# A change to a kernel

A Trainium2 kernel in raw Bass. Each change is traced through the code before it is run; then its result is given, and at the end why.

## The inputs

From the reference program:

~~~python
kernel_name = 'mk_vit_tower_d2_tok_img768_r4_bd6747'
~~~

The reference program's inputs, by name, type and shape:

~~~text
x: float32 [16, 3, 96, 96]
L0_tok_ln_gamma: float32 [3840]
L0_tok_ln_beta: float32 [3840]
L0_tok_W: float32 [192, 3840]
L0_tok_b: float32 [192]
L0_attn_Wqkv: float32 [576, 192]
L0_attn_Wproj: float32 [192, 192]
L0_attn_bproj: float32 [192]
L0_attn_s_q: float32 []
L0_attn_s_k: float32 []
L0_attn_s_v: float32 []
L0_attn_s_attn: float32 []
L0_attn_s_after: float32 []
L0_ffn_router_w: float32 [192, 8]
L0_ffn_router_b: float32 [8]
L0_ffn_w1: float32 [8, 192, 512]
L0_ffn_w2: float32 [8, 192, 512]
L0_ffn_w3: float32 [8, 512, 192]
L1_attn_ln1_w: float32 [192]
L1_attn_ln1_b: float32 [192]
L1_attn_ln2_w: float32 [192]
L1_attn_ln2_b: float32 [192]
L1_attn_in_proj_w: float32 [902, 192]
L1_attn_conv_w: float32 [512, 4]
L1_attn_conv_b: float32 [512]
L1_attn_dt_bias: float32 [6]
L1_attn_A_log: float32 [6]
L1_attn_D_skip: float32 [6]
L1_attn_ssm_norm_w: float32 [384]
L1_attn_out_proj_w: float32 [192, 384]
L1_attn_fc1_w: float32 [768, 192]
L1_attn_fc2_w: float32 [192, 384]
L1_ffn_router_w: float32 [8, 192]
L1_ffn_Wg: float32 [8, 768, 192]
L1_ffn_Wu: float32 [8, 768, 192]
L1_ffn_Wd: float32 [8, 192, 768]
~~~

## The kernel

This version passes the check below. Parts that the changes do not touch are left out, as marked.

~~~python
from contextlib import ExitStack
import numpy as np
import concourse.bass as bass
from concourse import mybir
ALU = mybir.AluOpType
ACT = mybir.ActivationFunctionType
F32 = mybir.dt.float32
BF16 = mybir.dt.bfloat16
I32 = mybir.dt.int32
U32 = mybir.dt.uint32
AX = mybir.AxisListType
P = 128
IMGS, CH, SIDE, PATCH = 16, 3, 96, 16
GRID = SIDE // PATCH
NTOK = GRID * GRID
T = IMGS * NTOK
TT = (T + P - 1) // P
TPAD = TT * P
LAST = T - (TT - 1) * P
D, DH, DM = 192, 96, 2
HB = IMGS // 2 * NTOK
WIN = GRID + 1
NWIN = IMGS * WIN * WIN
NCH = CH * 2 * 4
NALL = NCH + CH * 2
RING = 12
KTOK = PATCH * PATCH * CH * 5
PAIRS = IMGS // 2
HEADS, HD = 12, 16
HH = HEADS // 2
QLO, QHI, AHI = -4.0, 3.0, 7.0
MAGIC = 12582912.0
EPS = 1e-5
E = 8
SSH, SSD, SSN = 6, 64, 64
DI = SSH * SSD
DC = 4
HP = DI // P
SEG = NTOK + DC - 1
M1_TILES = (T + E * (P - 1)) // P
M2_TILES = (2 * T + E * (P - 1)) // P
M1_H, M2_H = 512, 768
WARM_START, WARM_SCORES, WARM_SORTED, WARM_NORM = 20, 6, 9, 12
TILE_BANK = (4, 5, 6, 7, 1)
SUMS = 8
N_CONST = 28
W2 = 2 * HH * NTOK
SEGW = SSH * NTOK
def token_sums(eng, first, src, row, tot, step):
    w = src.rearrange("p y (r x) -> p (y r) x", x=WIN)
    step(eng.tensor_tensor(row.rearrange("p y r x -> p (y r) x"), w[:, :, 0:GRID], w[:, :, 1:WIN], ALU.add))
    r = row.rearrange("p y (b r) x -> p y b (r x)", r=WIN)
    t = tot[:, 0:T].rearrange("p (b n) -> p b n", n=NTOK)
    step(eng.tensor_tensor(t, r[:, 0, :, 0:NTOK], r[:, 0, :, GRID:GRID + NTOK], ALU.add))
    step(eng.tensor_tensor(t, t, r[:, 1, :, 0:NTOK], ALU.add))
    step(eng.tensor_tensor(t, t, r[:, 1, :, GRID:GRID + NTOK], ALU.add))
    for wy in range(2):
        for xh in range(2):
            half = slice(64 * xh, 64 * xh + 64)
            c = src[half, 1 - wy].rearrange("p (b r x) -> p b r x", r=WIN, x=WIN)
            c = c[:, :, wy:wy + GRID, 1 - xh:1 - xh + GRID]
            th = tot[half, 0:T].rearrange("p (b r x) -> p b r x", r=GRID, x=GRID)
            step(eng.tensor_tensor(th, th, c, ALU.add))
def build(nc, A, out):
    with ExitStack() as ctx:
        def sb(name, shape, dt=F32, scope=ctx):
            return scope.enter_context(nc.sbuf_tensor(name, shape, dt))
        ps = ctx.enter_context(nc.psum_tensor("ps", [P, 8, 512], F32))
        def row_of(b, n, parts=P):
            return ps[0:parts, b:b + n, :].rearrange("p b n -> p (b n)")
        def two_halves(b, parts=P):
            return ps[0:parts, b:b + 2, 0:HB]
        def scratch(name, n, dt):
            return nc.dram_tensor(name, (n * P, D), dt, kind="Internal").ap()
        sorted_x = [scratch("sorted_x0", M1_TILES, F32), scratch("sorted_x1", M2_TILES, F32)]
        sorted_y = [scratch("sorted_y0", M1_TILES, BF16), scratch("sorted_y1", M2_TILES, F32)]
        ident = sb("ident", [P, P])
        identb = sb("identb", [P, P], BF16)
        ones = sb("ones", [P, P])
        onesb = sb("onesb", [P, P], BF16)
        earlier = sb("earlier", [P, P], BF16)
# ... lines 82 to 87 left out
        inv_k = sb("inv_k", [P, 1])
        eps_t = sb("eps_t", [P, 1])
        magic_t = sb("magic_t", [P, 1])
        neg_magic = sb("neg_magic", [P, 1])
        zeros = sb("zeros", [P, D])
        ones8 = sb("ones8", [P, E])
        busy = sb("busy", [P, 512], BF16)
        wqkv = sb("wqkv", [DH, DM, 3 * D])
# ... lines 96 to 113 left out
        arena = ExitStack()
# ... lines 115 to 117 left out
        w3 = [sb(f"w3_{i}", [P, M2_H // P, D]) for i in range(2)]
        h = sb("h", [P, TT, D])
        hb = sb("hb", [P, TT, D])
        xn = sb("xn", [P, TT, D])
        xt = sb("xt", [DH, DM, TPAD])
        xtp = sb("xtp", [DH, DM, IMGS, 64])
        st6 = sb("st6", [P, TT, 6])
# ... lines 125 to 142 left out
        pick = sb("pick", [P, 2, TT, E])
        slotf = sb("slotf", [P, 2, TT])
        slot = sb("slot", [P, 2, TT], I32)
        teb = sb("teb", [1, M2_TILES, E])
        tef = sb("tef", [1, M2_TILES])
        te = sb("te", [1, M2_TILES], I32)
        gsum = sb("gsum", [P, TT])
        gate = sb("gate", [P, 2, TT])
        arena = ExitStack()
# ... lines 152 to 160 left out
        tot = sb("tot", [P, 2, TPAD], scope=arena)
# ... lines 162 to 169 left out
        arena = ExitStack()
# ... lines 171 to 178 left out
        pre = sb("pre", [P, 2, W2], scope=arena)
# ... lines 180 to 184 left out
        rsc = sb("rsc", [P, 5], scope=arena)
        c_sc = sb("c_sc", [P, 4], scope=arena)
        arena.close()
        arena = ExitStack()
        xg = sb("xg", [P, M2_TILES, D], scope=arena)
        xgt = sb("xgt", [DH, DM, M2_TILES * P], scope=arena)
        sg = sb("sg", [P, 2, M2_H // 2], scope=arena)
        ht = sb("ht", [P, 2, M2_H // 2], scope=arena)
        ysb = [sb("ysb0", [P, 2, D], BF16, scope=arena), sb("ysb1", [P, 2, D], scope=arena)]
        yg = [sb("yg0", [P, 1, TT, D], BF16, scope=arena), sb("yg1", [P, 2, TT, D], scope=arena)]
        arena.close()
        arena = ExitStack()
# ... lines 197 to 217 left out
        S = {n: ctx.enter_context(nc.semaphore(n)) for n in """
            d_gam d_x0 d_x1 d_x2 d_w0 d_w1 d_w2 d_wu d_att d_ssm d_zero1 d_zero2 d_out
            d_scat1 d_scat2 d_xg0 d_xg1 d_xg2 d_xg3 d_w12a d_w12b d_w3a d_w3b d_ya d_yb d_yg
            g_const g_pad g_sq a_beta g_wout g_hb g_ssm
            v_c v_rs v_top a_cv a_dtr a_ssr v_wug v_weff v_st v_acc v_h v_bn v_mv v_xn v_xt v_qe v_ki v_vi v_pre v_clip v_oi v_ot
            v_var v_v2 v_lg v_oh v_slot v_te v_gt v_ht v_cv v_u v_one v_la g_av v_gm v_mix v_dtx v_ys v_yz
            v_x2 v_fc v_cs
            a_sq a_xp a_s12 a_std a_xt a_qf a_vf a_at a_of a_ot a_ex a_gt a_sg a_y a_cp a_z a_xs a_dt
            a_dec a_ysq a_fc
# ... lines 227 to 230 left out
        d_y = (S["d_ya"], S["d_yb"])
        MOE = (dict(n=M1_TILES, hid=M1_H, k=1, w12=A["m1_w12"], w3=A["m1_w3"], before=0),
               dict(n=M2_TILES, hid=M2_H, k=2, w12=A["m2_w12"], w3=A["m2_w3"], before=M1_TILES))
        N_ATT, N_SSM, N_FIRST = 16 * 7, 16 * 13, 10
        block = ctx.enter_context(nc.Block())
        @block.sync
        def _(sp):
            def load(dst, src, s):
                sp.dma_start(dst, src).then_inc(S[s], 16)
            load(gam[:], A["gam"], "d_gam")
            load(bet[:], A["bet"], "d_gam")
            load(wall[:, NCH:NALL, :], A["w_un"], "d_wu")
            for c in range(CH):
                load(wall[:, 8 * c:8 * c + 8, :], A["w_sh"][:, 8 * c:8 * c + 8, :], f"d_w{c}")
                load(xw[:, c], A["xw"][:, c], f"d_x{c}")
            for dst, name in ((wqkv, "wqkv"), (wproj, "wproj"), (bproj, "bproj"), (scales, "scales"),
                              (tok_b, "tok_b"), (rw[0], "rw1"), (rb1, "rb1")):
                load(dst[:], A[name], "d_att")
            for dst, name in ((rw[1], "rw2"), (inproj, "inproj"), (convw, "convw"), (convb, "convb"),
                              (dskip, "dskip"), (dtb, "dtb"), (alog, "alog"), (normw, "normw"),
                              (outproj, "outproj"), (fc1, "fc1"), (fc2, "fc2"), (ln1, "ln1"), (ln2, "ln2")):
                load(dst[:], A[name], "d_ssm")
            sp.wait_ge(S["g_const"], 1)
            for m in range(2):
                load(sorted_x[m].rearrange("(n p) d -> p n d", p=P),
                     zeros[:].unsqueeze(1).broadcast_to([P, MOE[m]["n"], D]), f"d_zero{m + 1}")
            def experts_io(m):
                r = MOE[m]
                n, hid, before = r["n"], r["hid"], r["before"]
                def expert(j):
                    return sp.value_load(te[0:1, bass.ds(j, 1)], min_val=0, max_val=E - 1)
                def up_weights(e, b):
                    sp.dma_start(w12[b][:, :, 0:2 * hid],
                                 r["w12"][bass.ds(e, 1)].rearrange("e p m n -> (e p) m n")).then_inc(d_w12[b], 16)
                def down_weights(e, b):
                    sp.dma_start(w3[b][:, 0:hid // P, :],
                                 r["w3"][bass.ds(e, 1)].rearrange("e p c n -> (e p) c n")).then_inc(d_w3[b], 16)
                sp.wait_ge(S["v_te"], m + 1)
                for b in range(2):
                    e = expert(b)
                    up_weights(e, b)
                    down_weights(e, b)
                sp.wait_ge(S[f"d_scat{m + 1}"], 16 * TT * r["k"])
                q = n // 4
                for i in range(4):
                    load(xg[:, q * i:q * i + q, :],
                         sorted_x[m].rearrange("(n p) d -> p n d", p=P)[:, q * i:q * i + q, :], f"d_xg{i}")
                with sp.Fori(1, n // 2) as i:
                    for b in range(2):
                        e = expert(i * 2 + b)
                        sp.wait_ge(S["p_gu"], i * 4 + (2 * b - 2 + 2 * before))
                        up_weights(e, b)
                        sp.wait_ge(S["p_y"], i * 2 + (b - 1 + before))
                        down_weights(e, b)
            experts_io(0)
            experts_io(1)
            for t in range(TT):
                rows = P if t < TT - 1 else LAST
                sp.wait_ge(S["v_h"], 4 * TT + 2 * t + 2)
                load(out[t * P:t * P + rows, :], h[0:rows, t, :], "d_out")
            sp.wait_ge(S["d_out"], 16 * TT)
        @block.gpsimd
        def _(pool):
            g = nc.gpsimd
            made = [0]
            def const(ins):
                made[0] += 1
                ins.then_inc(S["g_const"], 1)
                pool.wait_ge(S["g_const"], made[0])
            const(g.memset(zeros[:], 0.0))
            const(g.memset(ones[:], 1.0))
            const(g.memset(inv_k[:], 1.0 / KTOK))
            const(g.memset(eps_t[:], EPS))
# ... lines 304 to 310 left out
            assert made[0] == N_FIRST
            g.memset(xt[:, :, T:TPAD], 0.0).then_inc(S["g_pad"], 1)
            g.memset(xtp[:, :, :, NTOK:64], 0.0).then_inc(S["g_pad"], 1)
            n_sq = [0]
            def step(ins):
                n_sq[0] += 1
                ins.then_inc(S["g_sq"], 1)
                pool.wait_ge(S["g_sq"], n_sq[0])
            pool.wait_ge(S["a_sq"], 2)
            step(g.tensor_tensor(xsq[:, 0], xsq[:, 0], xsq[:, 1], ALU.add))
            pool.wait_ge(S["a_sq"], 3)
            step(g.tensor_tensor(xsq[:, 0], xsq[:, 0], xsq[:, 2], ALU.add))
            token_sums(g, 0, xsq[:, 0], row[:, 1], tot[:, 1], step)
# ... lines 324 to 347 left out
                         allow_small_or_imprecise_dtypes=True))
            const(g.iota(iota_t[:], pattern=[[1, M2_TILES], [0, E]], base=0, channel_multiplier=0,
                         allow_small_or_imprecise_dtypes=True))
            assert made[0] == N_CONST
            pool.wait_ge(S["v_h"], TT)
            g.memset(ki[:, :, :, NTOK:64], 0.0).then_inc(S["g_pad"], 1)
            g.memset(vi[:], 0.0).then_inc(S["g_pad"], 1)
            g.memset(at[:, :, W2:512], 0.0).then_inc(S["g_pad"], 1)
            g.memset(ot[:, :, T:TPAD], 0.0).then_inc(S["g_pad"], 1)
            pool.wait_ge(S["d_att"], N_ATT)
            g.tensor_tensor(hb[:], h[:], bproj[:].unsqueeze(1).broadcast_to([P, TT, D]), ALU.add)\
                .then_inc(S["g_hb"], 1)
            pool.wait_ge(S["d_ssm"], N_SSM)
            g.tensor_tensor(outproj[:], outproj[:], normw[:].unsqueeze(2).broadcast_to([P, HP, D]), ALU.mult)\
                .then_inc(S["g_wout"], 1)
            def experts_io(m):
                r = MOE[m]
                n, before = r["n"], r["before"]
                pool.wait_ge(S["v_slot"], m + 1)
                pool.wait_ge(S["v_xn"], TT * (2 if m == 0 else 6))
                pool.wait_ge(S[f"d_zero{m + 1}"], 16)
                for k in range(r["k"]):
                    for t in range(TT):
                        rows = P if t < TT - 1 else LAST
                        g.indirect_dma_start(
                            sorted_x[m], bass.IndirectOffsetOnAxis(ap=slot[0:rows, k, t:t + 1], axis=0),
                            xn[0:rows, t, :], None).then_inc(S[f"d_scat{m + 1}"], 16)
                with pool.Fori(0, n // 2) as i:
                    for b in range(2):
                        pool.wait_ge(S["a_y"], i * 2 + (b + 1 + before))
                        dst = sorted_y[m].rearrange("(n p) d -> n p d", p=P)[bass.ds(i * 2 + b, 1)]
                        g.dma_start(dst.rearrange("n p d -> (n p) d"), ysb[m][:, b, :]).then_inc(d_y[b], 16)
                for b in range(2):
                    pool.wait_ge(d_y[b], 8 * (n + before))
                for t in range(TT):
                    for k in range(r["k"]):
                        rows = P if t < TT - 1 else LAST
                        g.indirect_dma_start(
                            yg[m][0:rows, k, t, :], None, sorted_y[m],
                            bass.IndirectOffsetOnAxis(ap=slot[0:rows, k, t:t + 1], axis=0))\
                            .then_inc(S["d_yg"], 16)
            experts_io(0)
            pool.wait_ge(S["v_h"], 3 * TT)
            g.memset(xpad[:, :, :, 0:DC - 1], 0.0).then_inc(S["g_ssm"], 1)
            g.memset(xst[:, :, :, NTOK:64], 0.0).then_inc(S["g_ssm"], 1)
            g.memset(bt[:, :, NTOK:64], 0.0).then_inc(S["g_ssm"], 1)
            g.memset(yt[:, :, T:TPAD], 0.0).then_inc(S["g_ssm"], 1)
            g.memset(dtr[:, :, NTOK:64], 0.0).then_inc(S["g_ssm"], 1)
            g.memset(ssr[:, T:TPAD], 0.0).then_inc(S["g_ssm"], 1)
            pool.wait_ge(S["v_la"], 1)
            g.tensor_tensor(av[:].rearrange("p j h n -> p (j h) n"),
                            dtw[:, 1].rearrange("p j h -> p (j h)").unsqueeze(2)
                            .broadcast_to([P, PAIRS * SSH, NTOK]),
                            upto[:].unsqueeze(1).broadcast_to([P, PAIRS * SSH, NTOK]), ALU.mult)\
                .then_inc(S["g_av"], 1)
            pool.wait_ge(S["v_x2"], TT)
            g.tensor_tensor(hb[:], h[:], x2[:], ALU.add).then_inc(S["g_hb"], 1)
            experts_io(1)
        @block.scalar
        def _(act):
# ... lines 408 to 434 left out
            def deviations(i):
                for t in range(TT):
                    act.wait_ge(S["v_mv"], TT * (i - 1) + t + 1)
                    a.activation(std[:, t:t + 1], mv[:, t, 1:2], ACT.Sqrt, bias=eps_t[:])\
                        .then_inc(S["a_std"], 1)
            def transposed(i, padded=False, ln=None):
                act.wait_ge(S["p_tr"], 2 * i - 1)
                act.wait_ge(S["g_pad"], 2)
                src = row_of(0, 2, DH)[:, 0:T]
                dst = xt[:, 0, 0:T]
                if padded:
                    src = src.rearrange("p (b n) -> p b n", n=NTOK)
                    dst = xtp[:, 0, :, 0:NTOK]
                if ln is None:
                    a.copy(dst, src).then_inc(S["a_xt"], 1)
                else:
                    act.wait_ge(S["d_ssm"], N_SSM)
                    a.activation(dst, src, ACT.Identity, bias=ln[:, 1, 0:1],
                                 scale=ln[:, 0, 0:1]).then_inc(S["a_xt"], 1)
# ... lines 454 to 456 left out
            for r in range(4):
# ... lines 458 to 462 left out
                a.activation(qf[:, r, :].rearrange("p (b n) -> p b n", b=2), two_halves(4 + 2 * (r % 2), DH),
                             ACT.Identity,
                             bias=magic_t[0:DH, :], scale=rsc[0:DH, r // 2:r // 2 + 1]).then_inc(S["a_qf"], 1)
            act.wait_ge(S["g_pad"], 6)
            for j in range(PAIRS):
# ... lines 468 to 472 left out
            for q in range(4):
                act.wait_ge(S["p_av"], 2 * q + 2)
                a.activation(of[:, 2 * q:2 * q + 2, :].rearrange("p j d -> p (j d)"), ps[:, q, 0:2 * D],
                             ACT.Identity, bias=magic_t[:], scale=c_sc[:, 1:2]).then_inc(S["a_of"], 1)
            act.wait_ge(S["p_otr"], 1)
            a.copy(ot[:, 0, 0:T].rearrange("p (b n) -> p b n", n=NTOK),
                   ps[0:DH, 4, :].bitcast(BF16).rearrange("p (b n) -> p b n", n=64)[:, :, 0:NTOK])\
                .then_inc(S["a_ot"], 1)
            def experts(m):
                r = MOE[m]
                n, half, before = r["n"], r["hid"] // 2, r["before"]
                deviations(2 if m == 0 else 5)
                transposed(2 if m == 0 else 5)
                act.wait_ge(S["v_lg"], m + 1)
                s = slice(0, E) if m == 0 else slice(0, 1)
                a.activation(ex8[:, :, s], below[:, :, s], ACT.Exp).then_inc(S["a_ex"], 1)
                q = n // 4
# ... lines 490 to 493 left out
                def silu(j, s):
                    act.wait_ge(S["p_gu"], j * 2 + (s + 1 + 2 * before))
                    a.activation(sg[:, s, 0:half], ps[:, 2 * s, 0:half], ACT.Silu).then_inc(S["a_sg"], 1)
                def result(j, b, stored=None):
                    act.wait_ge(S["p_y"], j + (1 + before))
                    if stored is not None:
                        act.wait_ge(d_y[b], stored * 16 + 8 * before)
                    a.copy(ysb[m][:, b, :], ps[:, 4 + b, 0:D]).then_inc(S["a_y"], 1)
                silu(0, 0)
                silu(0, 1)
# ... lines 504 to 574 left out
        def _(dve):
            v = nc.vector
            chain = [0]
            def link(ins):
                chain[0] += 1
                ins.then_inc(S["v_c"], 1)
                dve.wait_ge(S["v_c"], chain[0])
# ... lines 582 to 598 left out
            def step(ins):
                n_st[0] += 1
                ins.then_inc(S["v_st"], 1)
                dve.wait_ge(S["v_st"], n_st[0])
# ... lines 603 to 626 left out
            v.tensor_scalar(var[:], var[:], 0.0, None, ALU.max).then_inc(S["v_var"], 1)
# ... lines 628 to 630 left out
            def embedded(t):
                dve.wait_ge(S["p_ht"], t + 1)
                link(v.scalar_tensor_tensor(out=h[:, t, :], in0=s12[:, 0, :], scalar=negmu[:, t:t + 1],
                                            in1=ps[:, TILE_BANK[t], 0:D], op0=ALU.mult, op1=ALU.add))
                v.scalar_tensor_tensor(out=h[:, t, :], in0=h[:, t, :], scalar=prstd[:, t:t + 1],
                                       in1=s12[:, 1, :], op0=ALU.mult, op1=ALU.add).then_inc(S["v_h"], 1)
            def statistics(i, t, src, between=None):
                v.bn_stats(st6[:, t, :], src[:, t, :]).then_inc(S["v_bn"], 1)
                if between is not None:
                    between()
                dve.wait_ge(S["v_bn"], TT * (i - 1) + t + 1)
                v.bn_aggr(mv[:, t, :], st6[:, t, :]).then_inc(S["v_mv"], 1)
            def layer_norm(i, tile, src, ready, base, stds):
                n_r = TT * (i - 1 if i < 3 else i - 2)
                def reciprocal(t):
                    dve.wait_ge(S["a_std"], stds + t + 1)
                    v.reciprocal(rstd[:, t:t + 1], std[:, t:t + 1]).then_inc(S["v_rs"], 1)
                def normalised(t):
                    dve.wait_ge(S["v_rs"], n_r + t + 1)
                    v.tensor_scalar(xn[:, t, :], src[:, t, :], mv[:, t, 0:1], rstd[:, t:t + 1],
                                    ALU.subtract, ALU.mult).then_inc(S["v_xn"], 1)
# ... lines 652 to 659 left out
            def transposed(i, padded=False, ln=None):
                dve.wait_ge(S["p_tr"], 2 * i)
                dve.wait_ge(S["g_pad"], 2)
                src = row_of(2, 2, DH)[:, 0:T]
                dst = xt[:, 1, 0:T]
                if padded:
                    src = src.rearrange("p (b n) -> p b n", n=NTOK)
                    dst = xtp[:, 1, :, 0:NTOK]
                if ln is None:
                    v.tensor_copy(dst, src).then_inc(S["v_xt"], 1)
                else:
                    dve.wait_ge(S["d_ssm"], N_SSM)
                    v.tensor_scalar(dst, src, ln[:, 0, 1:2], ln[:, 1, 1:2], ALU.mult, ALU.add)\
                        .then_inc(S["v_xt"], 1)
# ... lines 674 to 692 left out
            for i in range(2):
                r = slice(64 * i, 64 * i + 64)
                v.tensor_scalar(vi[r, i], vc[r], QHI, None, ALU.min).then_inc(S["v_vi"], 1)
            dve.wait_ge(S["g_pad"], 6)
            for m in range(DM):
                dve.wait_ge(S["a_qf"], m + 3)
                link(v.tensor_scalar(kc[:, m, :], qf[:, 2 + m, :], MAGIC, QLO, ALU.subtract, ALU.max))
                v.tensor_scalar(ki[:, m, :, 0:NTOK], kc[:, m, :].rearrange("p (b n) -> p b n", n=NTOK),
                                QHI, None, ALU.min).then_inc(S["v_ki"], 1)
            dve.wait_ge(S["v_cs"], 3)
            for j in range(PAIRS):
                dve.wait_ge(S["p_sc"], j + 1)
                if j >= 2:
                    dve.wait_ge(S["a_at"], j - 1)
                v.tensor_scalar(pre[:, j % 2, :], ps[:, 4 + j % 4, 0:W2], c_sc[:, 0:1], rsc[:, 3:4],
                                ALU.mult, ALU.mult).then_inc(S["v_pre"], 1)
                dve.wait_ge(S["v_pre"], j + 1)
                v.tensor_scalar(pre[:, j % 2, :], pre[:, j % 2, :], AHI, MAGIC, ALU.min, ALU.add)\
                    .then_inc(S["v_clip"], 1)
            for q in range(4):
                dve.wait_ge(S["a_of"], q + 1)
                j2 = slice(2 * q, 2 * q + 2)
                link(v.tensor_scalar(oc[:, j2], of[:, j2], MAGIC, QLO, ALU.subtract, ALU.max))
                v.tensor_scalar(oi[:, j2], oc[:, j2], QHI, None, ALU.min).then_inc(S["v_oi"], 1)
            dve.wait_ge(S["p_otr"], 2)
            v.tensor_copy(ot[:, 1, 0:T].rearrange("p (b n) -> p b n", n=NTOK),
# ... lines 719 to 721 left out
            def attended(t):
                dve.wait_ge(S["p_proj"], t + 1)
                v.scalar_tensor_tensor(out=h[:, t, :], in0=ps[:, TILE_BANK[t], 0:D], scalar=scales[:, 4:5],
                                       in1=hb[:, t, :], op0=ALU.mult, op1=ALU.add).then_inc(S["v_h"], 1)
            def experts(m, tile):
                r = MOE[m]
                n, half, before, K = r["n"], r["hid"] // 2, r["before"], r["k"]
                i_ln = 2 if m == 0 else 5
                layer_norm(i_ln, tile, h, "v_h", TT * (1 if m == 0 else 3),
                           TT + 1 if m == 0 else 3 * TT + 4)
# ... lines 732 to 749 left out
                    v.tensor_copy(ohb[:], oh[:, 0]).then_inc(S["v_oh"], 1)
# ... lines 751 to 753 left out
                    v.tensor_tensor(ohb[:], oh[:, 0], oh[:, 1], ALU.add).then_inc(S["v_oh"], 1)
# ... lines 755 to 763 left out
                link(v.tensor_reduce(tef[:, 0:n], teb[:, 0:n, :], AX.X, ALU.add))
                v.tensor_scalar(te[:, 0:n], tef[:, 0:n], float(E - 1), None, ALU.min).then_inc(S["v_te"], 1)
                link(v.tensor_tensor(base_e[:], cum_e[:], tiles_e[:], ALU.subtract))
                link(v.tensor_scalar(base_e[:], base_e[:], float(P), None, ALU.mult))
                link(v.tensor_tensor(rank_b[:], ps[:, 7, 0:TT * E].rearrange("p (t e) -> p t e", e=E),
                                     base_e[:].unsqueeze(1).broadcast_to([P, TT, E]), ALU.add))
                for k in range(K):
                    link(v.tensor_tensor(pick[:, k], rank_b[:], oh[:, k], ALU.mult))
                    link(v.tensor_reduce(slotf[:, k], pick[:, k], AX.X, ALU.add))
                v.tensor_copy(slot[:, 0:K], slotf[:, 0:K]).then_inc(S["v_slot"], 1)
                dve.wait_ge(S["a_ex"], m + 1)
                if K == 1:
# ... lines 776 to 782 left out
                for i in range(4):
                    dve.wait_ge(S["p_gt"], 8 * m + 2 * i + 2)
                    v.tensor_copy(xgt[:, 1, q * i * P:q * (i + 1) * P], ps[0:DH, 5 + 2 * (i % 2), 0:q * P])\
                        .then_inc(S["v_gt"], 1)
                def product(j, s):
                    dve.wait_ge(S["a_sg"], j * 2 + (s + 1 + 2 * before))
                    v.tensor_tensor(ht[:, s, 0:half], sg[:, s, 0:half], ps[:, 2 * s + 1, 0:half], ALU.mult)\
                        .then_inc(S["v_ht"], 1)
                with dve.Fori(0, n // 2) as i:
                    for b in range(2):
                        for s in range(2):
                            product(i * 2 + b, s)
                for t in range(TT):
                    rows = P if t < TT - 1 else LAST
                    dve.wait_ge(S["d_yg"], 16 * (TT * (1 if m else 0) + TT * K))
                    for k in range(K):
                        v.scalar_tensor_tensor(out=h[0:rows, t, :], in0=yg[m][0:rows, k, t, :],
                                               scalar=gate[0:rows, k, t:t + 1], in1=h[0:rows, t, :],
                                               op0=ALU.mult, op1=ALU.add).then_inc(S["v_h"], 1)
                        if K == 2 and k == 0:
                            dve.wait_ge(S["v_h"], 4 * TT + 2 * t + 1)
                    if m == 0:
                        dve.wait_ge(S["v_h"], 2 * TT + t + 1)
                        statistics(3, t, h)
            experts(0, attended)
            dve.wait_ge(S["a_std"], 2 * TT + 2)
            link(v.reciprocal(rstd[:], std[:]))
            link(v.tensor_tensor(var2[:], mv[:, :, 1], rstd[:], ALU.mult))
            v.tensor_tensor(var2[:], var2[:], rstd[:], ALU.mult).then_inc(S["v_v2"], 1)
            dve.wait_ge(S["a_std"], 2 * TT + 3)
            link(v.reciprocal(rstd2[:], std2[:]))
            link(v.tensor_tensor(rstd2[:], rstd2[:], rstd[:], ALU.mult))
            for dst, r in ((xn2, rstd2), (xn, rstd)):
                for t in range(TT):
                    v.tensor_scalar(dst[:, t, :], h[:, t, :], mv[:, t, 0:1], r[:, t:t + 1],
                                    ALU.subtract, ALU.mult).then_inc(S["v_xn"], 1)
            transposed(3, padded=True, ln=ln1)
            v.tensor_scalar(nega[:, 2], alog[:], 88.7, None, ALU.min).then_inc(S["v_u"], 1)
# ... lines 821 to 828 left out
            v.tensor_scalar(dtw[:, 3], dtw[:, 2], 1.0, None, ALU.add).then_inc(S["v_one"], 1)
# ... lines 830 to 846 left out
            v.tensor_scalar(dtw[:, 1], dtw[:, 1], 200.0, -1.0, ALU.min, ALU.mult).then_inc(S["v_la"], 1)
# ... lines 848 to 883 left out
                v.tensor_tensor(yt[:, r, 0:T], yt[:, r, 0:T], zs[:, r, :], ALU.mult).then_inc(S["v_yz"], 1)
            dve.wait_ge(S["a_std"], 2 * TT + 4)
            link(v.reciprocal(rstd2[:], std2[:]))
            def scanned(t):
                dve.wait_ge(S["p_out"], t + 1)
                v.scalar_tensor_tensor(out=x2[:, t, :], in0=ps[:, TILE_BANK[t], 0:D],
                                       scalar=rstd2[:, t:t + 1], in1=xn[:, t, :], op0=ALU.mult, op1=ALU.add)\
                    .then_inc(S["v_x2"], 1)
# ... lines 892 to 899 left out
            def fed_forward(t):
                dve.wait_ge(S["p_f2"], t + 1)
                v.tensor_tensor(h[:, t, :], ps[:, TILE_BANK[t], 0:D], hb[:, t, :], ALU.add)\
                    .then_inc(S["v_h"], 1)
            experts(1, fed_forward)
        @block.tensor
        def _(pe):
            mm = nc.tensor.matmul
            def keep_busy(bank, n):
                for _ in range(n):
                    mm(ps[:, bank, :], busy[:, 0:P], busy[:], start=True, stop=True)
            pe.wait_ge(S["g_const"], N_FIRST)
            keep_busy(0, WARM_START)
            def chunk(n, t):
                return mm(ps[:, TILE_BANK[t], 0:D], xp[:, n % RING, t * P:t * P + P], weff[:, n, :],
                          start=(n == 0), stop=(n == NCH - 1))
# ... lines 916 to 919 left out
                for t in range(TT):
                    ins = chunk(n, t)
                ins.then_inc(S["p_ch"], 1)
            pe.wait_ge(S["v_st"], SUMS + 2)
            pe.wait_ge(S["g_sq"], SUMS + 2)
            for t in range(TT):
                for s in range(2):
                    ins = mm(ps[:, 2, 2 * t + s:2 * t + s + 1], tot[:, s, t * P:t * P + P], inv_k[:],
                             start=True, stop=True)
            ins.then_inc(S["p_st"], 1)
            pe.wait_ge(S["v_weff"], 3 * CH)
            pe.wait_ge(S["a_xp"], NCH)
            for t in range(TT):
                for n in range(NCH - 8, NCH):
                    ins = chunk(n, t)
                ins.then_inc(S["p_ht"], 1)
                if t == 1:
                    for s in range(2):
                        pe.wait_ge(S["v_acc"], 1 if s == 0 else 5)
                        mm(ps[:, 3, s * D:s * D + D], ones[:], acc[:, s, :], start=True, stop=True)\
                            .then_inc(S["p_st"], 1)
            def transposes(i, src, count):
                for t in range(TT):
                    pe.wait_ge(S["v_xn"], count + t + 1)
                    for m in range(DM):
                        ins = nc.tensor.transpose(row_of(2 * m, 2, DH)[:, t * P:t * P + P],
                                                  src[:, t, m * DH:m * DH + DH], ident[:])
                        if t == TT - 1:
                            ins.then_inc(S["p_tr"], 1)
                    keep_busy(TILE_BANK[t % 4], 2)
                pe.wait_ge(S["a_xt"], i)
                pe.wait_ge(S["v_xt"], i)
            def windows(m, b):
                return xtp[:, m, 8 * b:8 * b + 8, 0:NTOK]
            transposes(1, xn, 0)
            pe.wait_ge(S["d_att"], N_ATT)
            for r in range(4):
                if r == 2:
# ... lines 958 to 970 left out
            def scores(j):
                if j == 0:
                    pe.wait_ge(S["a_vf"], 1)
                    keep_busy(0, WARM_SCORES)
                    pe.wait_ge(S["v_qe"], 2 * HH)
                    pe.wait_ge(S["v_ki"], 2)
                    pe.wait_ge(S["a_qf"], 4)
                if j >= 4:
                    pe.wait_ge(S["v_pre"], j - 3)
                for i in range(2):
                    for m in range(DM):
                        ins = mm(ps[64 * i:64 * i + 64, 4 + j % 4, m * HH * NTOK:(m + 1) * HH * NTOK],
                                 ki[:, m, 2 * j + i, :],
                                 qe[:, m, 2 * j + i].rearrange("p h n -> p (h n)"), start=True, stop=True)
                ins.then_inc(S["p_sc"], 1)
            def attend(j):
                if j == 0:
                    pe.wait_ge(S["v_vi"], 2)
                pe.wait_ge(S["a_at"], j + 1)
                for i in range(2):
                    for hh in range(HEADS):
                        ins = mm(ps[64 * i:64 * i + 64, j // 2, (j % 2) * D + hh * HD:(j % 2) * D + (hh + 1) * HD],
                                 at[:, j % 2, hh * NTOK:hh * NTOK + 64], vi[:, i, j, hh * HD:(hh + 1) * HD],
                                 start=True, stop=True)
                ins.then_inc(S["p_av"], 1)
            for j in range(PAIRS + 4):
                if j >= 4:
                    attend(j - 4)
                if j < PAIRS:
                    scores(j)
            for m in range(DM):
# ... lines 1002 to 1048 left out
                def up(j, b, s, wait=True):
                    if s == 0:
                        pe.wait_ge(d_w12[b], (j + (2 - b)) * 8 + 8 * before)
                    if wait:
                        pe.wait_ge(S["v_ht"], j * 2 + (s - 1 + 2 * before))
                    for g in range(2):
                        for c in range(tiles):
                            col = g * hid + (s * tiles + c) * P
                            for m in range(DM):
                                ins = mm(ps[:, 2 * s + g, c * P:c * P + P], w12[b][:, m, col:col + P],
                                         xgt[:, m, bass.ds(j * P, P)], start=(m == 0), stop=(m == 1))
                    ins.then_inc(S["p_gu"], 1)
                def down(j, b, s, wait=True):
                    pe.wait_ge(S["v_ht"], j * 2 + (s + 1 + 2 * before))
                    if s == 0:
                        pe.wait_ge(d_w3[b], (j + (2 - b)) * 8 + 8 * before)
                    if s == 0 and wait:
                        pe.wait_ge(S["a_y"], j + (before - 1))
                    for c in range(tiles):
                        ins = mm(ps[:, 4 + b, 0:D], ht[:, s, c * P:c * P + P], w3[b][:, s * tiles + c, :],
                                 start=(s == 0 and c == 0), stop=(s == 1 and c == tiles - 1))
                    if s == 1:
                        ins.then_inc(S["p_y"], 1)
# ... lines 1072 to 1133 left out
            def token_major(j):
                if j == 1:
                    pe.wait_ge(S["v_gm"], 1)
                if j >= 2:
                    pe.wait_ge(S["v_dtx"], j - 1)
                for r in range(HP):
                    ins = nc.tensor.transpose(ps[:, 6 + j % 2, r * P:r * P + P],
                                              xst[:, r, 2 * j:2 * j + 2, :].rearrange("p i n -> p (i n)"),
                                              ident[:])
                ins.then_inc(S["p_xs"], 1)
# ... lines 1144 to 1200 left out
def _halves(w):
    return w.reshape(DM, DH, -1).transpose(1, 0, 2)
def _chunks(w):
    return w.reshape(-1, P, w.shape[-1]).transpose(1, 0, 2)
def _patch_rows(w):
    n = w.shape[0]
    w = w.reshape(n, 2, 8, 2, 8, 5, CH)
    sh = np.stack([w[..., s, :] for s in (1, 3, 4, 2)])
    sh = sh.transpose(4, 3, 5, 6, 2, 0, 1)
    sh = sh.reshape(P, NCH, n)
    un = w[..., 0, :]
    un = un[:, ::-1, :, ::-1]
    un = un.transpose(3, 2, 4, 5, 1, 0).reshape(P, CH * 2, n)
    return sh, un
def _rows(w):
    return np.broadcast_to(w.reshape(1, -1), (P, w.size))
def kernel(**inputs):
# ... lines 1218 to 1241 left out
    L = "L1_attn_"
# ... lines 1243 to 1256 left out
    for name, arr in a.items():
        arrays["in_" + name] = np.ascontiguousarray(arr)
        aps[name] = nc.dram_tensor("in_" + name, arr.shape, mybir.dt.from_np(arr.dtype),
                                   kind="ExternalInput").ap()
    out = nc.dram_tensor("out_h", (T, D), F32, kind="ExternalOutput").ap()
# ... lines 1262 to 1265 left out
~~~

## The check

Each version is built for the chip and then run in the instruction-level simulator with its race detector on. The run must end, and the outputs must be finite and agree with the reference within bounds. A version can fail by a data race, a semaphore race, a deadlock, NaN or inf, wrong values, a read of memory that it has not written, or a refusal by the build. The simulator fills memory that was never written with NaN and refuses most reads of bytes that still belong to an earlier tile.

## Change 1, to the kernel above

~~~diff
--- before.py
+++ after.py
@@ -40,10 +40,10 @@
 M1_TILES = (T + E * (P - 1)) // P
 M2_TILES = (2 * T + E * (P - 1)) // P
 M1_H, M2_H = 512, 768
-WARM_START, WARM_SCORES, WARM_SORTED, WARM_NORM = 20, 6, 9, 12
+WARM_START, WARM_SCORES, WARM_SORTED, WARM_NORM = 20, 12, 9, 12
 TILE_BANK = (4, 5, 6, 7, 1)
 SUMS = 8
-N_CONST = 28
+N_CONST = 31
 W2 = 2 * HH * NTOK
 SEGW = SSH * NTOK
 def token_sums(eng, first, src, row, tot, step):
@@ -70,10 +70,12 @@
             return ps[0:parts, b:b + n, :].rearrange("p b n -> p (b n)")
         def two_halves(b, parts=P):
             return ps[0:parts, b:b + 2, 0:HB]
-        def scratch(name, n, dt):
-            return nc.dram_tensor(name, (n * P, D), dt, kind="Internal").ap()
-        sorted_x = [scratch("sorted_x0", M1_TILES, F32), scratch("sorted_x1", M2_TILES, F32)]
-        sorted_y = [scratch("sorted_y0", M1_TILES, BF16), scratch("sorted_y1", M2_TILES, F32)]
+        def scratch(name, rows, cols, dt):
+            return nc.dram_tensor(name, (rows, cols), dt, kind="Internal").ap()
+        sorted_x = [scratch("sorted_x0", M1_TILES * P, D + 1, F32),
+                    scratch("sorted_x1", M2_TILES * P, D + 1, F32)]
+        token_y = [scratch("token_y0", TPAD + P, D, BF16),
+                   scratch("token_y1", 2 * TPAD + P, D, F32)]
         ident = sb("ident", [P, P])
         identb = sb("identb", [P, P], BF16)
         ones = sb("ones", [P, P])
@@ -89,7 +91,7 @@
         eps_t = sb("eps_t", [P, 1])
         magic_t = sb("magic_t", [P, 1])
         neg_magic = sb("neg_magic", [P, 1])
-        zeros = sb("zeros", [P, D])
+        blank = sb("blank", [P, 2, D + 1])
         ones8 = sb("ones8", [P, E])
         busy = sb("busy", [P, 512], BF16)
         wqkv = sb("wqkv", [DH, DM, 3 * D])
@@ -118,7 +120,8 @@
         w3 = [sb(f"w3_{i}", [P, M2_H // P, D]) for i in range(2)]
         h = sb("h", [P, TT, D])
         hb = sb("hb", [P, TT, D])
-        xn = sb("xn", [P, TT, D])
+        xn_row = sb("xn_row", [P, TT, D + 1])
+        xn = xn_row[:, :, 0:D]
         xt = sb("xt", [DH, DM, TPAD])
         xtp = sb("xtp", [DH, DM, IMGS, 64])
         st6 = sb("st6", [P, TT, 6])
@@ -186,7 +189,8 @@
         c_sc = sb("c_sc", [P, 4], scope=arena)
         arena.close()
         arena = ExitStack()
-        xg = sb("xg", [P, M2_TILES, D], scope=arena)
+        xn_row2 = sb("xn_row2", [P, TT, D + 1], scope=arena)
+        xg = sb("xg", [P, M2_TILES, D + 1], scope=arena)
         xgt = sb("xgt", [DH, DM, M2_TILES * P], scope=arena)
         sg = sb("sg", [P, 2, M2_H // 2], scope=arena)
         ht = sb("ht", [P, 2, M2_H // 2], scope=arena)
@@ -220,7 +224,7 @@
             d_scat1 d_scat2 d_xg0 d_xg1 d_xg2 d_xg3 d_w12a d_w12b d_w3a d_w3b d_ya d_yb d_yg
             g_const g_pad g_sq a_beta g_wout g_hb g_ssm
             v_c v_rs v_top a_cv a_dtr a_ssr v_wug v_weff v_st v_acc v_h v_bn v_mv v_xn v_xt v_qe v_ki v_vi v_pre v_clip v_oi v_ot
-            v_var v_v2 v_lg v_oh v_slot v_te v_gt v_ht v_cv v_u v_one v_la g_av v_gm v_mix v_dtx v_ys v_yz
+            v_var v_v2 v_lg v_oh v_slot v_te v_gt v_ht v_cv v_u v_one a_xn2 g_id v_la g_av v_gm v_mix v_dtx v_ys v_yz
             v_x2 v_fc v_cs
             a_sq a_xp a_s12 a_std a_xt a_qf a_vf a_at a_of a_ot a_ex a_gt a_sg a_y a_cp a_z a_xs a_dt
             a_dec a_ysq a_fc
@@ -231,7 +235,7 @@
         d_y = (S["d_ya"], S["d_yb"])
         MOE = (dict(n=M1_TILES, hid=M1_H, k=1, w12=A["m1_w12"], w3=A["m1_w3"], before=0),
                dict(n=M2_TILES, hid=M2_H, k=2, w12=A["m2_w12"], w3=A["m2_w3"], before=M1_TILES))
-        N_ATT, N_SSM, N_FIRST = 16 * 7, 16 * 13, 10
+        N_ATT, N_SSM, N_FIRST = 16 * 7, 16 * 13, 13
         block = ctx.enter_context(nc.Block())
         @block.sync
         def _(sp):
@@ -250,10 +254,10 @@
                               (dskip, "dskip"), (dtb, "dtb"), (alog, "alog"), (normw, "normw"),
                               (outproj, "outproj"), (fc1, "fc1"), (fc2, "fc2"), (ln1, "ln1"), (ln2, "ln2")):
                 load(dst[:], A[name], "d_ssm")
-            sp.wait_ge(S["g_const"], 1)
+            sp.wait_ge(S["g_const"], 3)
             for m in range(2):
                 load(sorted_x[m].rearrange("(n p) d -> p n d", p=P),
-                     zeros[:].unsqueeze(1).broadcast_to([P, MOE[m]["n"], D]), f"d_zero{m + 1}")
+                     blank[:, m:m + 1, :].broadcast_to([P, MOE[m]["n"], D + 1]), f"d_zero{m + 1}")
             def experts_io(m):
                 r = MOE[m]
                 n, hid, before = r["n"], r["hid"], r["before"]
@@ -282,6 +286,12 @@
                         up_weights(e, b)
                         sp.wait_ge(S["p_y"], i * 2 + (b - 1 + before))
                         down_weights(e, b)
+                for b in range(2):
+                    sp.wait_ge(d_y[b], 8 * (n + before))
+                for k in range(r["k"]):
+                    y = token_y[m][k * TPAD:(k + 1) * TPAD, :].rearrange("(t p) d -> p t d", p=P)
+                    load(yg[m][:, k, 0:TT - 1, :], y[:, 0:TT - 1], "d_yg")
+                    load(yg[m][0:LAST, k, TT - 1, :], y[0:LAST, TT - 1], "d_yg")
             experts_io(0)
             experts_io(1)
             for t in range(TT):
@@ -297,7 +307,12 @@
                 made[0] += 1
                 ins.then_inc(S["g_const"], 1)
                 pool.wait_ge(S["g_const"], made[0])
-            const(g.memset(zeros[:], 0.0))
+            const(g.memset(blank[:], 0.0))
+            for m in range(2):
+                const(g.iota(blank[:, m, D:D + 1].bitcast(I32), pattern=[[0, 1]], base=(m + 1) * TPAD,
+                             channel_multiplier=1))
+            const(g.iota(xn_row[:, :, D:D + 1].bitcast(I32), pattern=[[P, TT], [0, 1]], base=0,
+                         channel_multiplier=1))
             const(g.memset(ones[:], 1.0))
             const(g.memset(inv_k[:], 1.0 / KTOK))
             const(g.memset(eps_t[:], EPS))
@@ -363,29 +378,28 @@
             def experts_io(m):
                 r = MOE[m]
                 n, before = r["n"], r["before"]
+                if m == 1:
+                    pool.wait_ge(S["v_h"], 4 * TT)
+                    g.iota(xn_row2[:, :, D:D + 1].bitcast(I32), pattern=[[P, TT], [0, 1]], base=TPAD,
+                           channel_multiplier=1).then_inc(S["g_id"], 1)
                 pool.wait_ge(S["v_slot"], m + 1)
                 pool.wait_ge(S["v_xn"], TT * (2 if m == 0 else 6))
                 pool.wait_ge(S[f"d_zero{m + 1}"], 16)
-                for k in range(r["k"]):
+                for k, rows_of in enumerate((xn_row, xn_row2)[0:r["k"]]):
+                    if k == 1:
+                        pool.wait_ge(S["a_xn2"], 1)
+                        pool.wait_ge(S["g_id"], 1)
                     for t in range(TT):
                         rows = P if t < TT - 1 else LAST
                         g.indirect_dma_start(
                             sorted_x[m], bass.IndirectOffsetOnAxis(ap=slot[0:rows, k, t:t + 1], axis=0),
-                            xn[0:rows, t, :], None).then_inc(S[f"d_scat{m + 1}"], 16)
-                with pool.Fori(0, n // 2) as i:
-                    for b in range(2):
-                        pool.wait_ge(S["a_y"], i * 2 + (b + 1 + before))
-                        dst = sorted_y[m].rearrange("(n p) d -> n p d", p=P)[bass.ds(i * 2 + b, 1)]
-                        g.dma_start(dst.rearrange("n p d -> (n p) d"), ysb[m][:, b, :]).then_inc(d_y[b], 16)
-                for b in range(2):
-                    pool.wait_ge(d_y[b], 8 * (n + before))
-                for t in range(TT):
-                    for k in range(r["k"]):
-                        rows = P if t < TT - 1 else LAST
-                        g.indirect_dma_start(
-                            yg[m][0:rows, k, t, :], None, sorted_y[m],
-                            bass.IndirectOffsetOnAxis(ap=slot[0:rows, k, t:t + 1], axis=0))\
-                            .then_inc(S["d_yg"], 16)
+                            rows_of[0:rows, t, :], None).then_inc(S[f"d_scat{m + 1}"], 16)
+                pool.wait_ge(S["d_xg3"], 16 * (m + 1))
+                for j in range(n):
+                    pool.wait_ge(S["a_y"], j + 1 + before)
+                    g.indirect_dma_start(
+                        token_y[m], bass.IndirectOffsetOnAxis(ap=xg[:, j, D:D + 1].bitcast(I32), axis=0),
+                        ysb[m][:, j % 2, :], None).then_inc(d_y[j % 2], 16)
             experts_io(0)
             pool.wait_ge(S["v_h"], 3 * TT)
             g.memset(xpad[:, :, :, 0:DC - 1], 0.0).then_inc(S["g_ssm"], 1)
@@ -483,6 +497,9 @@
                 n, half, before = r["n"], r["hid"] // 2, r["before"]
                 deviations(2 if m == 0 else 5)
                 transposed(2 if m == 0 else 5)
+                if m == 1:
+                    act.wait_ge(S["v_xn"], 6 * TT)
+                    a.copy(xn_row2[:, :, 0:D], xn[:]).then_inc(S["a_xn2"], 1)
                 act.wait_ge(S["v_lg"], m + 1)
                 s = slice(0, E) if m == 0 else slice(0, 1)
                 a.activation(ex8[:, :, s], below[:, :, s], ACT.Exp).then_inc(S["a_ex"], 1)
@@ -704,7 +721,7 @@
                 dve.wait_ge(S["p_sc"], j + 1)
                 if j >= 2:
                     dve.wait_ge(S["a_at"], j - 1)
-                v.tensor_scalar(pre[:, j % 2, :], ps[:, 4 + j % 4, 0:W2], c_sc[:, 0:1], rsc[:, 3:4],
+                v.tensor_scalar(pre[:, j % 2, :], ps[:, 4 + j % 3, 0:W2], c_sc[:, 0:1], rsc[:, 3:4],
                                 ALU.mult, ALU.mult).then_inc(S["v_pre"], 1)
                 dve.wait_ge(S["v_pre"], j + 1)
                 v.tensor_scalar(pre[:, j % 2, :], pre[:, j % 2, :], AHI, MAGIC, ALU.min, ALU.add)\
@@ -794,7 +811,7 @@
                             product(i * 2 + b, s)
                 for t in range(TT):
                     rows = P if t < TT - 1 else LAST
-                    dve.wait_ge(S["d_yg"], 16 * (TT * (1 if m else 0) + TT * K))
+                    dve.wait_ge(S["d_yg"], 16 * (2 if m == 0 else 6))
                     for k in range(K):
                         v.scalar_tensor_tensor(out=h[0:rows, t, :], in0=yg[m][0:rows, k, t, :],
                                                scalar=gate[0:rows, k, t:t + 1], in1=h[0:rows, t, :],
@@ -920,13 +937,6 @@
                 for t in range(TT):
                     ins = chunk(n, t)
                 ins.then_inc(S["p_ch"], 1)
-            pe.wait_ge(S["v_st"], SUMS + 2)
-            pe.wait_ge(S["g_sq"], SUMS + 2)
-            for t in range(TT):
-                for s in range(2):
-                    ins = mm(ps[:, 2, 2 * t + s:2 * t + s + 1], tot[:, s, t * P:t * P + P], inv_k[:],
-                             start=True, stop=True)
-            ins.then_inc(S["p_st"], 1)
             pe.wait_ge(S["v_weff"], 3 * CH)
             pe.wait_ge(S["a_xp"], NCH)
             for t in range(TT):
@@ -934,6 +944,13 @@
                     ins = chunk(n, t)
                 ins.then_inc(S["p_ht"], 1)
                 if t == 1:
+                    pe.wait_ge(S["v_st"], SUMS + 2)
+                    pe.wait_ge(S["g_sq"], SUMS + 2)
+                    for u in range(TT):
+                        for s in range(2):
+                            ins = mm(ps[:, 2, 2 * u + s:2 * u + s + 1], tot[:, s, u * P:u * P + P], inv_k[:],
+                                     start=True, stop=True)
+                    ins.then_inc(S["p_st"], 1)
                     for s in range(2):
                         pe.wait_ge(S["v_acc"], 1 if s == 0 else 5)
                         mm(ps[:, 3, s * D:s * D + D], ones[:], acc[:, s, :], start=True, stop=True)\
@@ -975,11 +992,11 @@
                     pe.wait_ge(S["v_qe"], 2 * HH)
                     pe.wait_ge(S["v_ki"], 2)
                     pe.wait_ge(S["a_qf"], 4)
-                if j >= 4:
-                    pe.wait_ge(S["v_pre"], j - 3)
+                if j >= 3:
+                    pe.wait_ge(S["v_pre"], j - 2)
                 for i in range(2):
                     for m in range(DM):
-                        ins = mm(ps[64 * i:64 * i + 64, 4 + j % 4, m * HH * NTOK:(m + 1) * HH * NTOK],
+                        ins = mm(ps[64 * i:64 * i + 64, 4 + j % 3, m * HH * NTOK:(m + 1) * HH * NTOK],
                                  ki[:, m, 2 * j + i, :],
                                  qe[:, m, 2 * j + i].rearrange("p h n -> p (h n)"), start=True, stop=True)
                 ins.then_inc(S["p_sc"], 1)
@@ -993,9 +1010,10 @@
                                  at[:, j % 2, hh * NTOK:hh * NTOK + 64], vi[:, i, j, hh * HD:(hh + 1) * HD],
                                  start=True, stop=True)
                 ins.then_inc(S["p_av"], 1)
-            for j in range(PAIRS + 4):
-                if j >= 4:
-                    attend(j - 4)
+            for j in range(PAIRS + 3):
+                if j >= 3:
+                    keep_busy(7, 5 if j == 3 else 1)
+                    attend(j - 3)
                 if j < PAIRS:
                     scores(j)
             for m in range(DM):
~~~

### Trace

1. The hunks in order.
- Constants: WARM_SCORES becomes 12 and N_CONST 31.
- DRAM: `sorted_x` rows widen to D + 1. `sorted_y` gives way to `token_y` (768 and 1408 rows).
- SBUF: `zeros` becomes `blank` [P,2,193]. `xn` becomes a view of `xn_row`. `xn_row2` joins the expert arena and `xg` widens.
- Semaphores `a_xn2` and `g_id` are new; N_FIRST is 13.
- sync: the fill reads `blank` after g_const 3. `yg` loads from `token_y` go on d_yg.
- gpsimd: id iotas; scatters of D + 1 columns; a static loop that scatters `ysb` by ids from `xg`; the gathers go.
- scalar: a copy into `xn_row2`.
- vector: `pre` reads bank 4 + j % 3; the d_yg counts change.
- tensor: the sums matmuls move behind t == 1; scores use three banks; `keep_busy(7, ...)` is added; attend lags by 3.

2. Constants. T = 576, TT = 5, TPAD = 640, LAST = 64, M1_TILES = 1592 // 128 = 12, M2_TILES = 2168 // 128 = 16. One memset is replaced by a memset and three iotas, so 10 becomes 13 and 28 becomes 31. `sp.wait_ge(S["g_const"], 3)` covers the memset and both `blank` iotas, because `const` waits after each instruction. The counts agree.

3. Are the ids legal and in range? `xn_row` holds t*128 + p, at most 639. `xn_row2` adds 640, at most 1279. `blank` holds 640 + p or 1280 + p, ending at 767 and 1407, the last rows of `token_y`. All are int32 bits in 4-byte columns, moved by DMAs without a cast. `normalised` writes through `xn`, columns 0:D, so the id column survives. Other uses of `xn` and `xg` partly lie in lines left out.

4. Does `xn_row2` overwrite live arena bytes? The iota waits `v_h` 4*TT = 20, when embedded, attended, the first experts and fed_forward have each given 5; the printed SSM and feed-forward chain ends in those adds. The copy waits v_xn 30, the last normalisation. The copy writes columns 0:D and the iota column D, so they are disjoint. The k = 1 scatter waits on `a_xn2` and `g_id`. The occupants of the arena in the omitted lines cannot be listed in full, but nothing printed conflicts.
The growth is 776 bytes for `blank`, 20 for `xn_row` and 3924 in the arena; the total cannot be formed.

5. Is `xg` complete when its ids are read? The pool waits only d_xg3 of the four load counts. It also waits `a_y` j + 1 + before. A first a_y follows ACT's `result`, PE's down, and DVE's `product`, which stands after all four `xgt` copies with their `p_gt` waits. PE's own d_xg waits before those transposes are in lines left out. No missing order is shown here.

6. Buffer reuse of `ysb`. Tile j uses slot j % 2 and semaphore d_y[j % 2]; each gets n / 2 increments of 16, or 8n. For m = 0 the totals are 96 each, and after m = 1 224 = 8*(16 + 12). `result` waits `d_y[b]` before a slot is rewritten, so each semaphore has one transfer in flight. sync waits both totals before it reads `token_y`.

7. Are the `yg` loads whole? For k the view has 640 rows: t = 0..3 with 128 partitions, then 64 rows of t = 4. Two loads give 32; four more give 96 in all. DVE waits 16*2 and 16*6. Every real token has a slot whose id names its row, so each row that is read was written. This closes.

8. Three score banks. j = 0, 1, 2 take 4, 5, 6; j = 3 returns to 4 and waits v_pre 1, whose instruction was the read of bank 4. At j = 7, bank 5 waits v_pre 5, the read by j = 4. attend(0) at trip 3 needs a_at 1, which comes from scores(0), already issued. pre(2) needs a_at 1, likewise. At trip 10 attend(7) needs a_at 8, after every score. No cycle appears.
Bank 7: its last printed reader is `two_halves(6)` in qf, and scores(0) waited a_qf 4 before the first `keep_busy(7, 5)`. `attended` reads it only after the later projection.

9. The moved sums. The p_st order is still sums, then two acc. They now follow the waits for v_weff 3*CH and a_xp NCH and two p_ht. Could DVE or ACT wait p_st before it finishes v_weff or a_xp? The lines between DVE's `step` and `v_var`, and ACT's opening, are left out, so no cycle is established. Bank 2 is outside TILE_BANK; `tot` must live until p_st, and the embedding needs its statistics first.

10. What orders successive output scatters against each other? The pool issues
`g.indirect_dma_start(token_y[m], ... xg[:, j, D:D + 1] ...).then_inc(d_y[j % 2], 16)`
after `pool.wait_ge(S["a_y"], j + 1 + before)`. For j = 0 it waits a_y 1, then for j = 1 a_y 2. The second `result` writes the other slot, so no reuse wait in it concerns tile 0's transfer. No printed wait puts d_ya of tile 0 before the issue of tile 1.

11. Do the two write the same bytes? A padding row in partition p of any tile keeps `blank`'s id, 640 + p. Within one DMA these are unique, but the id does not depend on j. For m = 0 there are 12 tiles and only 576 tokens, so at most four tiles hold a real token in partition 127. At least eight tiles send partition 127 to row 767. Among twelve tiles no eight can be pairwise non-adjacent, so some pair j, j + 1 writes row 767 whatever the routing.

12. Does the shared queue order them? The Trainium skill's DMA page says that two DMAs through one engine are not ordered in their writes, and that the completion semaphore is the order available. The wait two tiles later, through slot reuse, orders j with j + 2 but not j with j + 1. This is an unordered write after write in DRAM. The old code had no such pair: `bass.ds(i * 2 + b, 1)` gave every tile its own block, and the scatters into `sorted_x` go to distinct slots.
No load reads rows 640..767, since sync reads t rows below TPAD, so the values would remain right. The conflict itself does not depend on that.

13. Weighing. Constants, banks, counts and ids close; the moved sums rest partly on omitted lines. The standing fault is the shared padding rows of `token_y`, certain to be written by adjacent, unordered scatters. It harms no number, so a detector that does not follow the rows of an indirect write, or that takes one queue as ordered, would let it through. The forecast is a data race in DRAM, met first in the first expert layer, with a pass the main alternative.

Verdict before the run: it fails with a data race (chance of passing: 45 in 100).

### Result

The version failed with a data race.

~~~text
RaceCondition: Single-core race (core 0)
WRITE(token_y0) without proper synchronization with prior op WRITE(token_y0) that updates d_ya to 16, but this WRITE only waited on d_ya >= 0. Both are SDMA packets (numbered per (queue, engine) ring, over the whole run, in the order their producers registered them): prior is packet #5 on SWDGE queue 0 (qPoolDynamic) engine 6; current is packet #6 on SWDGE queue 0 (qPoolDynamic) engine 6: same ring (engine 6), but no packet from #5 up to (not including) #6 carries DMB or WB, and a bit on the later packet itself orders nothing before it. Remedy: DMB or WB on the earlier packet (or one between t [cut]
Prior Instruction I-450 :  PL DMACopy out=[dt.bfloat16@token_y0_set:[[192, 768], [1, 192]]] in=[dt.bfloat16@ysb0_set:[[384, 128], [1, 192]], dt.int32@xg_set+192:[[3088, 128], [1, 1]], R[Pool_last_index_448]] queue=qPoolDynamic mode=Copy oob_is_err=True cce_op=AluOpType.bypass single_packet=False ant_dge_precooked=False  update:S[d_ya]+=16
Current Instruction I-454 :  PL DMACopy out=[dt.bfloat16@token_y0_set:[[192, 768], [1, 192]]] in=[dt.bfloat16@ysb0_set+192:[[384, 128], [1, 192]], dt.int32@xg_set+385:[[3088, 128], [1, 1]], R[Pool_last_index_452]] queue=qPoolDynamic mode=Copy oob_is_err=True cce_op=AluOpType.bypass single_packet=False ant_dge_precooked=False  update:S[d_yb]+=16
~~~

## Trying a fix

Steps 10 to 12 found this: I-450 is tile 0's scatter (`ysb0_set`, d_ya 16), I-454 tile 1's (offset 192, d_yb), both into `token_y0`, packets #5 and #6 on engine 6. The later scatter must wait for the earlier one's full count, in both layers.

~~~diff
--- before.py
+++ after.py
@@ -398,4 +398,6 @@
                 for j in range(n):
                     pool.wait_ge(S["a_y"], j + 1 + before)
+                    if j >= 1:
+                        pool.wait_ge(d_y[(j - 1) % 2], 16 * ((j + 1) // 2) + 8 * before)
                     g.indirect_dma_start(
                         token_y[m], bass.IndirectOffsetOnAxis(ap=xg[:, j, D:D + 1].bitcast(I32), axis=0),
~~~

Tile j now waits for tile j - 1's whole count: d_ya 16 at j = 1, d_yb 16 at j = 2, and 96 more in the second layer. The awaited transfer is already issued, so no cycle arises, and the semaphore's next increment comes from tile j + 1, after the wait. The chain orders all padding writes. What remains is a hidden fault in the later arena reuse or in the second layer's copy, where lines are left out. Chance of passing: 85 in 100.

The patched version passed the check.

The pass confirms that waiting for the previous tile's full count closes the reported race, with no deadlock; it does not single out the shared rows, and the patched version was not run on a chip. The patch cures the fault and gives up the overlap of two output scatters. The cause says "must wait", but distinct padding rows for each tile would also remove the conflict. The loop serves both layers, so no other printed place needs mending.

## Why change 1 failed

The Trainium skill's page "DMA: Bandwidth & Descriptors" gives the rule: a shared queue does not order two DMA writes, while the full completion count does. Before the change `bass.ds(i * 2 + b, 1)` gave each tile its own block, so stores in flight never met.

On a chip (not run) the values should be unharmed: `yg` loads only rows below `K * TPAD`, so the contested rows are never read.

The trace in hindsight. The forecast of step 13 was right. Steps 10 to 12 decided it, and their count holds: floor(576 / 128) = 4, so at least 8 of 12 tiles pad partition 127, and at most 6 of 12 can be pairwise non-adjacent.

The failure settles part of step 13's doubt: the detector does not take the ring as ordering these two writes. The first kernel's unwaited scatters into distinct rows of `sorted_x` passed, which fits a detector that follows rows. Step 6's "one transfer in flight" and step 12's order of j with j + 2 leaned on `result` calls that are left out; in the patched version the pool's own waits supply that order. Step 9 and part of step 5 also rest on omitted lines. The pass shows no second fault.

To carry over. When per-tile block writes become scatters by id, check that padding rows too get distinct destinations across DMAs in flight, or that a completion wait orders those DMAs, even if nobody reads the rows.
